# A change to a kernel

A Trainium2 kernel in Tile for eight cores. Each change is traced through the code before it is run; then its result is given, and at the end why.

## The inputs

From the reference program:

~~~python
kernel_name = 'mk_xattn_ffn_d1_seqx_r8_d7d099'
_drawn_inputs = setup_float32
def setup_float32(seed: int=0):
    np.random.seed(seed)
    _w = jnp.asarray
    def _rec_inputs():
        import jax
        import jax.numpy as jnp
        _rk = jax.random.key(0)
        x = 7.22e-05 + 1 * jax.random.normal(jax.random.fold_in(_rk, 1), (64, 64, 256), jnp.float32)
        _lenS = 64 - jax.random.randint(jax.random.fold_in(_rk, 7), (64,), 0, max(1, 64 // 4) + 1, jnp.int32)
        _lenS2 = 64 - jax.random.randint(jax.random.fold_in(_rk, 8), (64,), 0, max(1, 64 // 4) + 1, jnp.int32)
        _ctx_512P = jax.random.normal(jax.random.fold_in(_rk, 11), (64, 16, 64), jnp.float32)
        _ctx_512c = jax.random.dirichlet(jax.random.fold_in(_rk, 511), 0.3 * jnp.ones((16,), jnp.float32), (64, 64))
        _ctx_512t = jnp.einsum('bsk,bkd->bsd', _ctx_512c, _ctx_512P)
        _ctx_512t = _ctx_512t * jax.lax.rsqrt(jnp.mean(jnp.square(_ctx_512t)) + 1e-12) * 0.953939
        ctx_512 = -0.000514642 + 1.00011 * (_ctx_512t + 0.3 * jax.random.normal(jax.random.fold_in(_rk, 611), (64, 64, 64), jnp.float32))
        return (x, ctx_512)
    x, ctx_512 = _rec_inputs()
    def _L0_xattn_setup():
        import jax, jax.numpy as jnp
        import numpy as np
        B, S, E = (2, 256, 256)
        QH, KVH = (32, 8)
        D = E // QH
        G = QH // KVH
        DROPOUT = 1.0
        key = jax.random.key(0)
        k1, k2, k3 = jax.random.split(key, 3)
        q = jax.random.normal(k1, (B, S, E), dtype=jnp.float32)
        k = jax.random.normal(k2, (B, S, E // G), dtype=jnp.float32)
        v = jax.random.normal(k3, (B, S, E // G), dtype=jnp.float32)
        return {'q': q, 'k': k, 'v': v}
    _L0_xattn_all = _L0_xattn_setup()
    _L0_xattn_in = {k: v for k, v in _L0_xattn_all.items() if k in ()}
    del _L0_xattn_all
    def _L0_ffn_setup():
        import jax, jax.numpy as jnp
        import numpy as np
        HIDDEN = 256
        INTER = 96
        N_EXPERTS = 32
        TOP_K = 8
        key = jax.random.key(0)
        k = jax.random.split(key, 5)
        s = 1.0 / np.sqrt(HIDDEN)
        return {'hidden_states': jax.random.normal(k[0], (1, 128, HIDDEN), jnp.float32), 'gate_w': jax.random.normal(k[1], (HIDDEN, N_EXPERTS), jnp.float32) * s, 'w_gate': jax.random.normal(k[2], (N_EXPERTS, HIDDEN, INTER), jnp.float32) * s, 'w_up': jax.random.normal(k[3], (N_EXPERTS, HIDDEN, INTER), jnp.float32) * s, 'w_down': jax.random.normal(k[4], (N_EXPERTS, INTER, HIDDEN), jnp.float32) * (1.0 / np.sqrt(INTER))}
    _L0_ffn_all = _L0_ffn_setup()
    _L0_ffn_in = {k: v for k, v in _L0_ffn_all.items() if k in ('gate_w', 'w_gate', 'w_up', 'w_down')}
    del _L0_ffn_all
    return {'x': x, 'ctx_512': ctx_512, 'L0_ffn_gate_w': _L0_ffn_in['gate_w'], 'L0_ffn_w_gate': _L0_ffn_in['w_gate'], 'L0_ffn_w_up': _L0_ffn_in['w_up'], 'L0_ffn_w_down': _L0_ffn_in['w_down']}
def setup_float32(seed=0):
    import zlib
    import numpy as np
    out = dict(_drawn_inputs(seed))
    spreads = {}
    factors = {}
    for name, (base, spread) in spreads.items():
        noise = np.random.default_rng([zlib.crc32(name.encode()), seed]).standard_normal(out[name].shape)
        drawn = base * np.exp(spread * noise) if base else spread * noise
        out[name] = jnp.asarray(drawn.astype(out[name].dtype))
    for name, factor in factors.items():
        out[name] = (out[name] * factor).astype(out[name].dtype)
    return out
def setup_inputs():
    return {k: jnp.asarray(v).astype(jnp.bfloat16) for k, v in setup_float32(0).items()}
~~~

## The kernel

This version passes the check below. Lines that stand in the diff are not repeated here, as marked.

~~~python
import numpy as np
import ml_dtypes
import concourse.bass as bass
from concourse import mybir
F32 = mybir.dt.float32
BF16 = mybir.dt.bfloat16
# ... lines 7 to 12 stand in the diff
CAP = 2048
# ... lines 14 to 31 stand in the diff
    x, ctx = ins["x"], ins["ctx_512"]
    gw_d, wg_d, wu_d, wd_d = (ins["L0_ffn_gate_w"], ins["L0_ffn_w_gate"],
                              ins["L0_ffn_w_up"], ins["L0_ffn_w_down"])
# ... lines 35 to 106 stand in the diff
            nc.vector.bn_aggr(mv[:], s6[:])
            ve = st.tile([128, 1], F32, name="ve")
# ... lines 109 to 176 stand in the diff
                    for c in range(2):
# ... lines 178 to 300 stand in the diff
~~~

## The check

Each version is built for the chip and then run in the instruction-level simulator with its race detector on. The run must end, and the outputs must be finite and agree with the reference within bounds. A version can fail by a data race, a semaphore race, a deadlock, NaN or inf, wrong values, a read of memory that it has not written, or a refusal by the build. The simulator fills memory that was never written with NaN and refuses most reads of bytes that still belong to an earlier tile. Tile gives a tile its slot at its first write; tiles of one tag take their slots in the order in which the code first writes them, while other ready work may be reordered; a deadlock over slots is found when the kernel is built. The race detector takes semaphore waits and drains, with what follows from them, as order. Queue order serves between TensorE's matmuls and transposes, except in the row-tile case below; on another engine it does not order a compute instruction's write after an earlier compute instruction's read, whatever the distance. It also counts as data races, when nothing orders them, two engines on one PSUM bank and 32-partition quadrant, reads included; two matmuls from different row tiles of one tiling mode into one bank and quadrant; and two Pool instructions in which different Q7 cores both read or both write the same 16 partitions, the cores being counted from each operand's start partition. A wait on an engine's compute instruction covers its earlier compute instructions. Most reads of SBUF or PSUM bytes last written under another tensor's name are refused, padding included.

## Change 1, to the kernel above

~~~diff
--- before.py
+++ after.py
@@ -7,6 +7,7 @@
 ALU = mybir.AluOpType
 ACTF = mybir.ActivationFunctionType
 AX = mybir.AxisListType
+ENG = mybir.EngineType
 NC = 8
 NT = 4
 E = 32
@@ -14,18 +15,25 @@
 SCALE = 1.0 / float(np.sqrt(8.0))
 def input_shard_spec():
     ax = ("core_a", "core_b", "hbm")
-    return {"x": (ax, None, None), "ctx_512": (ax, None, None)}
+    return {
+        "L0_ffn_w_gate": (ax, None, None),
+        "L0_ffn_w_up": (ax, None, None),
+        "L0_ffn_w_down": (ax, None, None),
+    }
 def _consts():
     ident = np.eye(128, dtype=np.float32)
     upper = np.triu(np.ones((128, 128), np.float32), 1)
     ones = np.ones((128, 128), np.float32)
+    mall = np.zeros((128, 128), np.float32)
+    mall[::16, :] = 1.0
+    before = np.zeros((128, 8), np.float32)
+    for r in range(8):
+        before[16 * r, r + 1:] = 1.0
     selh = np.zeros((128, 16, 2, 64), np.float32)
     for p in range(128):
         h = p % 32
         selh[p, h // 2, h % 2, :] = 1.0
-    tbl = np.zeros((128, 16), np.float32)
-    tbl[:, :8] = 1.0
-    a = np.concatenate([ident, upper, ones, selh.reshape(128, 2048), tbl], 1)
+    a = np.concatenate([ident, selh.reshape(128, 2048), upper, ones, mall, before], 1)
     return a.astype(ml_dtypes.bfloat16)
 def kernel(tc, ins, outs):
     nc = tc.nc
@@ -35,72 +43,67 @@
     out = outs[0]
     cdram = nc.inline_tensor(_consts(), name="kconsts")
     groups = [list(range(8))]
-    pid = nc.vector.partition_id()
+    pid_sp = nc.sync.partition_id()
     with (
         tc.sbuf_pool(name="big", bufs=1) as big,
         tc.sbuf_pool(name="work", bufs=2) as work,
-        tc.sbuf_pool(name="st", bufs=2) as st,
+        tc.sbuf_pool(name="st", bufs=4) as st,
+        tc.psum_pool(name="ps", bufs=7) as ps,
+        tc.psum_pool(name="pacc", bufs=1) as pacc,
     ):
         xs = big.tile([128, NT, 256], BF16, name="xs")
-        xv = x[:, :, :].rearrange("(t two) s f -> (two s) t f", two=2)
-        for t in range(NT):
-            nc.sync.dma_start(out=xs[:, t, :], in_=xv[:, t, :])
         cs = big.tile([128, NT, 64], BF16, name="cs")
-        nc.scalar.dma_start(out=cs[:], in_=ctx[:, :, :].rearrange("(t two) s f -> (two s) t f", two=2))
-        con = big.tile([128, 128 * 3 + 2048 + 16], BF16, name="con")
-        nc.scalar.dma_start(out=con[:, 0:128], in_=cdram[:, 0:128])
-        cv = big.tile([128, 8, 64], BF16, name="cv")
-        cvv = ctx[:, :, :].rearrange("b s f -> s b f")
-        nc.scalar.dma_start(out=cv[0:64], in_=cvv)
-        nc.scalar.dma_start(out=cv[64:128], in_=cvv)
-        nc.scalar.dma_start(out=con[:, 128:], in_=cdram[:, 128:])
+        cv = big.tile([128, NT, 2, 64], BF16, name="cv")
+        NCON = 128 + 2048 + 384 + 8
+        con = big.tile([128, NCON], BF16, name="con")
         ident = con[:, 0:128]
-        upper = con[:, 128:256]
-        ones = con[:, 256:384]
-        selh = con[:, 384:384 + 2048].rearrange("p (h c) -> p h c", h=16)
-        tblc = con[:, 384 + 2048:]
+        selh = con[:, 128:128 + 2048].rearrange("p (h c) -> p h c", h=16)
+        upper = con[:, 2176:2304]
+        ones = con[:, 2304:2432]
+        mall = con[:, 2432:2560]
+        before = con[:, 2560:2568]
         gw = big.tile([128, 2, E], BF16, name="gw")
-        nc.sync.dma_start(out=gw[:], in_=gw_d[:, :].rearrange("(p j) e -> p j e", j=2))
-        wgr = big.tile([128, E, 2, 96], BF16, name="wgr")
-        wur = big.tile([128, E, 2, 96], BF16, name="wur")
-        wg = big.tile([128, 8, 2, 3, 128], BF16, name="wg")
-        wu = big.tile([128, 8, 2, 3, 128], BF16, name="wu")
-        wd = big.tile([128, 8, 3, 256], BF16, name="wd")
-        for q in range(8):
-            es = slice(4 * q, 4 * q + 4)
-            nc.sync.dma_start(out=wgr[:, es].rearrange("p e j i -> p e (j i)"),
-                              in_=wg_d[es, :, :].rearrange("e (p j) i -> p e (j i)", j=2))
-            nc.sync.dma_start(out=wur[:, es].rearrange("p e j i -> p e (j i)"),
-                              in_=wu_d[es, :, :].rearrange("e (p j) i -> p e (j i)", j=2))
-        for el in range(4):
-            for m in range(3):
-                nc.sync.dma_start(
-                    out=wd[32 * el:32 * el + 32, :, m, :],
-                    in_=wd_d[:, :, :].rearrange("(q el) (m i) h -> el m i q h", el=4, m=3)[el, m])
+        wgr = big.tile([128, 4, 2, 96], BF16, name="wgr")
+        wur = big.tile([128, 4, 2, 96], BF16, name="wur")
+        wds = big.tile([128, 3, 256], BF16, name="wds")
+        snd = [big.tile([128, 2, 2, 128], BF16, name=f"snd{m}") for m in range(3)]
+        wgu = [big.tile([128, NC, 2, 2, 128], BF16, name=f"wgu{m}") for m in range(3)]
+        wd = big.tile([128, NC, 3, 256], BF16, name="wd")
+        cz = big.tile([128, 4, NT, 8, 4, 8], BF16, name="cz")
+        vb = big.tile([128, 8, 8, 2, 9], BF16, name="vb")
         mhalf = big.tile([128, 1], F32, name="mhalf")
-        nc.gpsimd.memset(mhalf[:], -0.5)
-        cz = big.tile([128, NT, 4, 8, 4, 8], BF16, name="cz")
-        nc.vector.memset(cz[:], 0.0)
-        vb = big.tile([128, 8, 8, 2, 9], BF16, name="vb")
-        nc.gpsimd.memset(vb[:], 0.0)
-        nc.gpsimd.memset(vb[0:64, :, :, 0, 8:9], 1.0)
-        nc.gpsimd.memset(vb[64:128, :, :, 1, 8:9], 1.0)
-        for t in range(NT):
-            for g in range(4):
-                nc.gpsimd.tensor_copy(cz[:, t, g, :, g, :], cs[:, t, :].rearrange("p (k d) -> p k d", k=8))
-        nc.gpsimd.tensor_copy(vb[0:64, :, :, 0, 0:8], cv[0:64].rearrange("p b (k d) -> p b k d", k=8))
-        nc.gpsimd.tensor_copy(vb[64:128, :, :, 1, 0:8], cv[64:128].rearrange("p b (k d) -> p b k d", k=8))
-        for q in range(8):
-            for raw, w in ((wgr, wg), (wur, wu)):
-                for j in range(2):
-                    nc.gpsimd.tensor_copy(w[:, q, j].rearrange("p m (e i) -> p e m i", e=4),
-                                          raw[:, 4 * q:4 * q + 4, j, :].rearrange("p e (m i) -> p e m i", m=3))
+        mpid = big.tile([128, 128], BF16, name="mpid")
         x1 = big.tile([128, NT, 256], F32, name="x1")
         xT = big.tile([128, 2, 512], BF16, name="xT")
-        h = big.tile([128, 8, 3, 512], BF16, name="h")
-        wbc = big.tile([128, 8, 512], BF16, name="wbc")
-        lg = big.tile([128, NT, E], F32, name="lg")
-        def layernorm(src, dst):
+        h = big.tile([128, 3, NC, 512], BF16, name="h")
+        wbc = big.tile([128, NC, 512], BF16, name="wbc")
+        mk = big.tile([128, NT, E], BF16, name="mk")
+        wgt = big.tile([128, NT, E], F32, name="wgt")
+        fin = [big.tile([128, NC, 256], BF16, name=f"fin{t}") for t in range(NT)]
+        rcnt = [big.tile([128, E], BF16, name=f"rcnt{i}") for i in range(3)]
+        xv = x[:, :, :].rearrange("(t r two) s f -> r (two s) t f", t=NT, two=2)
+        cvw = ctx[:, :, :].rearrange("(t r two) s f -> r (two s) t f", t=NT, two=2)
+        cvv = ctx[:, :, :].rearrange("(t r two) s f -> r s t two f", t=NT, two=2)
+        nc.scalar.dma_start(out=con[:, 0:128], in_=cdram[:, 0:128])
+        nc.scalar.dma_start(out=wgr[:].rearrange("p e j i -> p e (j i)"),
+                            in_=wg_d[:, :, :].rearrange("e (p j) i -> p e (j i)", j=2))
+        nc.scalar.dma_start(out=wur[:].rearrange("p e j i -> p e (j i)"),
+                            in_=wu_d[:, :, :].rearrange("e (p j) i -> p e (j i)", j=2))
+        nc.sync.dma_start(out=xs[:, 0:1], in_=xv[bass.ds(pid_sp, 1), :, 0:1, :].rearrange("a p t f -> (a p) t f"))
+        nc.sync.dma_start(out=cs[:], in_=cvw[bass.ds(pid_sp, 1)].rearrange("a p t f -> (a p) t f"))
+        nc.sync.dma_start(out=xs[:, 1:4], in_=xv[bass.ds(pid_sp, 1), :, 1:4, :].rearrange("a p t f -> (a p) t f"))
+        nc.scalar.dma_start(out=con[:, 128:NCON], in_=cdram[:, 128:NCON])
+        for k in range(2):
+            for t in range(NT):
+                nc.sync.dma_start(out=cv[64 * k:64 * k + 64, t],
+                                  in_=cvv[bass.ds(pid_sp, 1), :, t].rearrange("a s two f -> (a s) two f"))
+        nc.sync.dma_start(out=gw[:], in_=gw_d[:, :].rearrange("(p j) e -> p j e", j=2))
+        for el in range(4):
+            nc.scalar.dma_start(out=wds[32 * el:32 * el + 32],
+                                in_=wd_d[:, :, :].rearrange("el (m i) h -> el i m h", m=3)[el])
+        def bank(dt=F32, cols=512):
+            return ps.tile([128, cols], dt, name="bk", tag="bk")
+        def ln_stats(src):
             s6 = st.tile([128, 6], F32, name="s6")
             nc.vector.bn_stats(s6[:], src)
             mv = st.tile([128, 2], F32, name="mv")
@@ -109,68 +112,96 @@
             nc.vector.tensor_scalar(out=ve[:], in0=mv[:, 1:2], scalar1=1e-5, scalar2=None, op0=ALU.add)
             rs = st.tile([128, 1], F32, name="rs")
             nc.gpsimd.tensor_tensor(out=rs[:], in0=ve[:], in1=mhalf[:], op=ALU.pow)
-            nc.vector.tensor_scalar(out=dst, in0=src, scalar1=mv[:, 0:1], scalar2=rs[:],
+            return mv, rs
+        def ln_apply(dst, src, s):
+            nc.vector.tensor_scalar(out=dst, in0=src, scalar1=s[0][:, 0:1], scalar2=s[1][:],
                                     op0=ALU.subtract, op1=ALU.mult)
         with (
-            tc.psum_pool(name="ap", bufs=4) as ap,
-            tc.psum_pool(name="gp", bufs=4) as gp,
+            tc.collective(replica_groups=groups, sems=11,
+                          shared_outs=[w[:] for w in wgu] + [wd[:]] + [f[:] for f in fin] + [r[:] for r in rcnt]) as cc,
+            tc.manual_schedule(engines={ENG.PE, ENG.DVE, ENG.Activation, ENG.Pool}),
         ):
-            def bank(dt=F32, cols=512):
-                return ap.tile([128, cols], dt, name="bk", tag="bk")
-            def attention(t):
-                xn = work.tile([128, 256], BF16, name="xn")
-                layernorm(xs[:, t, :], xn[:])
+            sem = list(cc.sems)
+            def send(dst, src, pat):
+                s = sem.pop(0)
+                inc = cc.remote_dma_broadcast_einops(dst, src, remote_sem=s, repeat=pat)
+                return lambda: cc.wait_inc(s, inc, acquire=[dst])
+            A = [dict() for _ in range(NT)]
+            def czcopy(t0, t1):
+                for g in range(4):
+                    nc.vector.tensor_copy(cz[:, g, t0:t1, :, g, :].rearrange("p t k d -> p (t k) d"),
+                                          cs[:, t0:t1, :].rearrange("p t (k d) -> p (t k) d", k=8))
+            def K(t):
                 kps = bank(BF16, 1024)
-                kv4 = kps[:].rearrange("p (c b g n) -> p c b g n", c=2, b=2, g=4)
+                kv = kps[:].rearrange("p (c b g n) -> p c b g n", c=2, b=2, g=4)
                 for c in range(2):
                     for g in range(4):
-                        nc.tensor.transpose(kv4[:, c, :, g, :],
-                                            cz[:, t, g, 4 * c:4 * c + 4].rearrange("p k g d -> p (k g d)"), ident)
-                KB = work.tile([128, 2, 2, 4, 64], BF16, name="KB")
+                        nc.tensor.transpose(kv[:, c, :, g, :],
+                                            cz[:, g, t, 4 * c:4 * c + 4].rearrange("p k g d -> p (k g d)"), ident)
+                KB = big.tile([128, 2, 2, 4, 64], BF16, name=f"KB{t}")
                 nc.scalar.copy(KB[:].rearrange("p c b g n -> p (c b g n)"), kps[:])
+                A[t]["KB"] = KB
+            def L(t):
+                xn = work.tile([128, 256], BF16, name="xn")
+                ln_apply(xn[:], xs[:, t, :], A[t]["s"])
                 qps = bank(BF16, 1024)
                 for c in range(2):
                     nc.tensor.transpose(qps[:, c * 128:c * 128 + 128], xn[:, c * 128:c * 128 + 128], ident)
-                qT = work.tile([128, 2, 128], BF16, name="qT")
+                qT = big.tile([128, 2, 128], BF16, name=f"qT{t}")
                 nc.scalar.copy(qT[:].rearrange("p c n -> p (c n)"), qps[:, 0:256])
+                A[t]["qT"] = qT
+            def Smm(t):
+                qT, KB = A[t]["qT"], A[t]["KB"]
                 sc = [bank() for _ in range(4)]
                 for c in range(2):
                     for b in range(2):
                         for r in range(4):
                             rr = slice(32 * r, 32 * r + 32)
-                            nc.tensor.matmul(sc[r][64 * b:64 * b + 64, 256 * c:256 * c + 256].rearrange("p (g n) -> p g n", g=4),
-                                             lhsT=qT[rr, c, 64 * b:64 * b + 64], rhs=KB[rr, c, b],
+                            nc.tensor.matmul(sc[r][64 * b:64 * b + 64, 256 * c:256 * c + 256],
+                                             lhsT=qT[rr, c, 64 * b:64 * b + 64],
+                                             rhs=KB[rr, c, b].rearrange("p g n -> p (g n)"),
                                              start=True, stop=True, tile_position=(32 * r, 64 * b))
-                nm = work.tile([128, 2, 4, 4], BF16, name="nm")
-                for r in range(4):
-                    nc.vector.tensor_reduce(out=nm[:, :, r, :], in_=sc[r][:].rearrange("p (c g n) -> p c g n", c=2, g=4),
+                A[t]["sc"] = sc
+                A[t]["nm"] = work.tile([128, 2, 4, 4], BF16, name="nm")
+            def Sred(t, rs):
+                for r in rs:
+                    nc.vector.tensor_reduce(out=A[t]["nm"][:, :, r, :],
+                                            in_=A[t]["sc"][r][:].rearrange("p (c g n) -> p c g n", c=2, g=4),
                                             axis=AX.X, op=ALU.max, negate=True)
+            def Sm(t):
                 nmr = work.tile([128, 4, 32], BF16, name="nmr")
-                nc.vector.tensor_copy(nmr[:], nm[:].rearrange("p c r g -> p (c r g)").unsqueeze(1).broadcast_to([128, 4, 32]))
+                nc.vector.tensor_copy(nmr[:], A[t]["nm"][:].rearrange("p c r g -> p (c r g)").unsqueeze(1).broadcast_to([128, 4, 32]))
                 mps = bank(BF16, 1024)
                 nc.tensor.transpose(mps[:, 0:128], nmr[:].rearrange("p r h -> p (r h)"), ident)
                 mT = work.tile([128, 128], BF16, name="mT")
                 nc.scalar.copy(mT[:], mps[:, 0:128])
-                st_ = [bank() for _ in range(4)]
+                A[t]["mT"] = mT
+            def T(t):
+                qT, KB, mT = A[t]["qT"], A[t]["KB"], A[t]["mT"]
+                sb = [bank() for _ in range(4)]
                 for b in range(2):
                     for c in range(2):
                         for j in range(2):
                             o = ((b * 2 + c) * 2 + j) * 64
                             for r in range(4):
                                 rr = slice(32 * r, 32 * r + 32)
-                                nc.tensor.matmul(st_[r][:, o:o + 64], lhsT=KB[rr, c, b, 2 * j:2 * j + 2, :].rearrange("p g n -> p (g n)"),
+                                nc.tensor.matmul(sb[r][:, o:o + 64],
+                                                 lhsT=KB[rr, c, b, 2 * j:2 * j + 2, :].rearrange("p g n -> p (g n)"),
                                                  rhs=qT[rr, c, 64 * b:64 * b + 64], start=True, stop=False,
                                                  tile_position=(32 * r, 0))
                             for r in range(4):
                                 rr = slice(32 * r, 32 * r + 32)
-                                nc.tensor.matmul(st_[r][:, o:o + 64], lhsT=selh[rr, 8 * c + 2 * r + j, :],
+                                nc.tensor.matmul(sb[r][:, o:o + 64], lhsT=selh[rr, 8 * c + 2 * r + j, :],
                                                  rhs=mT[rr, 64 * b:64 * b + 64], start=False, stop=True,
                                                  tile_position=(32 * r, 0))
-                P = []
+                A[t]["sb"] = sb
+            def X(t):
+                A[t]["P"] = []
                 for r in range(4):
                     pr = work.tile([128, 2, 2, 2, 64], BF16, name=f"P{r}")
-                    nc.scalar.activation(pr[:].rearrange("p b c j n -> p (b c j n)"), st_[r][:], ACTF.Exp, scale=SCALE)
-                    P.append(pr)
+                    nc.scalar.activation(pr[:].rearrange("p b c j n -> p (b c j n)"), A[t]["sb"][r][:], ACTF.Exp, scale=SCALE)
+                    A[t]["P"].append(pr)
+            def Vmm(t):
                 av = bank()
                 avv = av[:, 0:288].rearrange("p (h n) -> p h n", n=18)
                 for r in range(4):
@@ -178,123 +209,255 @@
                         for j in range(2):
                             for b in range(2):
                                 nc.tensor.matmul(avv[64 * b:64 * b + 64, 8 * c + 2 * r + j, :],
-                                                 lhsT=P[r][:, b, c, j, :],
+                                                 lhsT=A[t]["P"][r][:, b, c, j, :],
                                                  rhs=vb[:, 2 * t + b, 4 * c + r].rearrange("p g n -> p (g n)"),
                                                  start=True, stop=True, tile_position=(0, 64 * b))
-                avh = av[:, 0:288].rearrange("p (h n) -> p h n", n=9)
+                A[t]["av"] = av
+            def Vnorm(t):
+                avh = A[t]["av"][:, 0:288].rearrange("p (h n) -> p h n", n=9)
                 rc = st.tile([128, 32], F32, name="rc")
                 nc.vector.reciprocal(rc[:], avh[:, :, 8])
                 at = work.tile([128, 32, 8], F32, name="at")
                 nc.vector.tensor_tensor(out=at[:], in0=avh[:, :, 0:8], in1=rc[:].unsqueeze(2).broadcast_to([128, 32, 8]), op=ALU.mult)
                 nc.vector.tensor_tensor(out=x1[:, t, :], in0=at[:].rearrange("p h d -> p (h d)"), in1=xs[:, t, :], op=ALU.add)
+                A[t]["s2"] = ln_stats(x1[:, t, :])
+            def Vx(t):
                 xn2 = work.tile([128, 256], BF16, name="xn2")
-                layernorm(x1[:, t, :], xn2[:])
+                ln_apply(xn2[:], x1[:, t, :], A[t]["s2"])
                 tps = bank(BF16, 1024)
                 for j in range(2):
                     nc.tensor.transpose(tps[:, j * 128:j * 128 + 128], xn2[:].rearrange("p (a j) -> p j a", j=2)[:, j, :], ident)
                 nc.scalar.copy(xT[:, :, 128 * t:128 * t + 128], tps[:, 0:256].rearrange("p (j n) -> p j n", j=2))
+            def Lg(t):
                 lps = bank()
                 for j in range(2):
                     nc.tensor.matmul(lps[:, 0:E], lhsT=xT[:, j, 128 * t:128 * t + 128], rhs=gw[:, j, :],
                                      start=(j == 0), stop=(j == 1))
-                nc.vector.tensor_copy(lg[:, t, :], lps[:, 0:E])
-            def ffn1(half, steps):
-                ts_ = slice(256 * half, 256 * half + 256)
-                for s in steps:
-                    g = gp.tile([128, 512], F32, name="gu", tag="gu")
-                    u = gp.tile([128, 512], F32, name="gu", tag="gu")
-                    for w, ps in ((wg, g), (wu, u)):
-                        for k in range(2):
-                            q, m = divmod(2 * s + k, 3)
-                            for j in range(2):
-                                nc.tensor.matmul(ps[:, 256 * k:256 * k + 256],
-                                                 lhsT=w[:, q, j, m],
-                                                 rhs=xT[:, j, ts_], start=(j == 0), stop=(j == 1))
-                    sg = work.tile([128, 512], BF16, name="sg")
-                    nc.scalar.activation(sg[:], g[:], ACTF.Silu)
-                    hv = h[:].rearrange("p q m n -> p (q m) n")[:, 2 * s:2 * s + 2, ts_]
-                    nc.vector.tensor_tensor(out=hv, in0=sg[:].rearrange("p (k n) -> p k n", k=2),
-                                            in1=u[:].rearrange("p (k n) -> p k n", k=2), op=ALU.mult)
-            for t in range(4):
-                attention(t)
-            mk = big.tile([128, NT, E], BF16, name="mk")
-            wgt = big.tile([128, NT, E], F32, name="wgt")
-            for t in range(NT):
+                l = lps[:, 0:E]
                 t8 = st.tile([128, 8], F32, name="t8")
-                nc.vector.max(out=t8[:], in_=lg[:, t, :])
+                nc.vector.max(out=t8[:], in_=l)
+                d = st.tile([128, E], F32, name="d")
+                nc.vector.tensor_scalar(out=d[:], in0=l, scalar1=t8[:, 0:1], scalar2=None, op0=ALU.subtract)
                 z = st.tile([128, E], F32, name="z")
-                nc.vector.match_replace(out=z[:], in_to_replace=t8[:], in_values=lg[:, t, :], imm_value=-3.0e38)
-                nc.vector.tensor_tensor(out=mk[:, t, :], in0=z[:], in1=lg[:, t, :], op=ALU.not_equal)
-                nmx = st.tile([128, 1], F32, name="nmx")
-                nc.vector.tensor_scalar(out=nmx[:], in0=t8[:, 0:1], scalar1=-1.0, scalar2=None, op0=ALU.mult)
-                ex = st.tile([128, E], F32, name="ex")
-                nc.scalar.activation(ex[:], lg[:, t, :], ACTF.Exp, bias=nmx[:])
+                nc.vector.match_replace(out=z[:], in_to_replace=t8[:], in_values=l, imm_value=-3.0e38)
+                nc.vector.tensor_tensor(out=mk[:, t, :], in0=z[:], in1=l, op=ALU.not_equal)
+                th = st.tile([128, E], F32, name="th")
+                nc.scalar.activation(th[:], d[:], ACTF.Tanh, scale=0.5)
+                A[t]["th"] = th
+            def Wt(t):
+                th = A[t]["th"]
+                om = st.tile([128, E], F32, name="om")
+                nc.vector.tensor_scalar(out=om[:], in0=th[:], scalar1=-1.0, scalar2=1.0, op0=ALU.mult, op1=ALU.add)
+                nc.vector.reciprocal(om[:], om[:])
                 pm = st.tile([128, E], F32, name="pm")
+                nc.vector.scalar_tensor_tensor(out=pm[:], in0=th[:], scalar=1.0, in1=om[:], op0=ALU.add, op1=ALU.mult)
+                pk = st.tile([128, E], F32, name="pk")
                 den = st.tile([128, 1], F32, name="den")
-                nc.vector.scalar_tensor_tensor(out=pm[:], in0=ex[:], scalar=1.0, in1=mk[:, t, :], op0=ALU.mult, op1=ALU.mult, accum_out=den[:])
+                nc.vector.scalar_tensor_tensor(out=pk[:], in0=pm[:], scalar=1.0, in1=mk[:, t, :], op0=ALU.mult, op1=ALU.mult, accum_out=den[:])
                 rd = st.tile([128, 1], F32, name="rd")
                 nc.vector.reciprocal(rd[:], den[:])
-                nc.vector.tensor_scalar(out=wgt[:, t, :], in0=pm[:], scalar1=rd[:], scalar2=None, op0=ALU.mult)
-            cps = bank()
-            for t in range(NT):
-                nc.tensor.matmul(cps[:, 0:E], lhsT=ones, rhs=mk[:, t, :], start=(t == 0), stop=(t == NT - 1))
-            cnt = big.tile([128, E], F32, name="cnt")
-            nc.vector.tensor_copy(cnt[:], cps[:, 0:E])
-            allc = big.tile([128, NC, E], F32, name="allc")
-            with tc.collective(replica_groups=groups, shared_outs=[allc[:]], sems=1) as cc:
-                inc = cc.remote_dma_broadcast_einops(allc[:], cnt[:], remote_sem=cc.sems[0], repeat="R p f -> S p R f")
-                cc.wait_inc(cc.sems[0], inc, acquire=[allc[:]])
-            for s in range(12):
-                ffn1(0, [s])
-            for s in range(12):
-                ffn1(1, [s])
-            am = st.tile([128, NC, E], F32, name="am")
-            nc.vector.tensor_tensor(out=am[:], in0=allc[:], in1=tblc[:, bass.ds(8 - pid, 8)].unsqueeze(2).broadcast_to([128, NC, E]), op=ALU.mult)
-            off = st.tile([128, E], F32, name="off")
-            nc.vector.tensor_reduce(out=off[:], in_=am[:].rearrange("p r e -> p e r"), axis=AX.X, op=ALU.add)
-            pps = bank()
-            ppv = pps[:, 0:128].rearrange("p (t e) -> p t e", t=NT)
-            for t in range(NT):
-                for t2 in range(t):
-                    nc.tensor.matmul(ppv[:, t, :], lhsT=ones, rhs=mk[:, t2, :], start=(t2 == 0), stop=False)
-                nc.tensor.matmul(ppv[:, t, :], lhsT=upper, rhs=mk[:, t, :], start=(t == 0), stop=True)
-            pos = st.tile([128, NT, E], F32, name="pos")
-            nc.vector.tensor_tensor(out=pos[:], in0=ppv, in1=off[:].unsqueeze(1).broadcast_to([128, NT, E]), op=ALU.add)
-            wf = big.tile([128, NT, E], BF16, name="wf")
-            nc.vector.scalar_tensor_tensor(out=wf[:].rearrange("p t e -> p (t e)"), in0=pos[:].rearrange("p t e -> p (t e)"), scalar=float(CAP),
-                                           in1=wgt[:].rearrange("p t e -> p (t e)"), op0=ALU.is_lt, op1=ALU.mult)
-            wrep = big.tile([128, NT, E, 32], BF16, name="wrep")
-            nc.gpsimd.tensor_copy(wrep[:].rearrange("p t e i -> p (t e) i"),
-                                  wf[:].rearrange("p t e -> p (t e)").unsqueeze(2).broadcast_to([128, NT * E, 32]))
-            for q in range(8):
-                wps = bank()
-                for t in range(NT):
-                    nc.tensor.matmul(wps[:, 128 * t:128 * t + 128], lhsT=wrep[:, t, 4 * q:4 * q + 4, :].rearrange("p e i -> p (e i)"),
-                                     rhs=ident, start=True, stop=True)
-                nc.scalar.copy(wbc[:, q, :], wps[:])
-        hw = big.tile([128, 8, 3, 512], BF16, name="hw")
-        for half in range(2):
-            hs = slice(256 * half, 256 * half + 256)
-            for q in range(8):
-                nc.vector.tensor_tensor(out=hw[:, q, :, hs], in0=h[:, q, :, hs],
-                                        in1=wbc[:, q, hs].unsqueeze(1).broadcast_to([128, 3, 256]), op=ALU.mult)
-        fin = big.tile([128, NT, NC, 256], BF16, name="fin")
-        with (
-            tc.psum_pool(name="dp", bufs=1) as dp,
-            tc.collective(replica_groups=groups, shared_outs=[fin[:]], sems=NT) as cc,
-        ):
-            for t in range(NT):
-                acc = dp.tile([128, 256], F32, name=f"acc{t}")
+                wo = wgt[:, t, :]
+                if t < 2:
+                    wf = st.tile([128, E], BF16, name="wf")
+                    A[t]["wf"] = wf
+                    wo = wf[:]
+                nc.vector.tensor_scalar(out=wo, in0=pk[:], scalar1=rd[:], scalar2=None, op0=ALU.mult)
+            waits = {}
+            def Cnt(i):
+                cps = bank()
+                tl = [0, 1] if i == 0 else [i + 1]
+                for k, t in enumerate(tl):
+                    nc.tensor.matmul(cps[:, 0:E], lhsT=ones, rhs=mk[:, t, :], start=(k == 0), stop=(k == len(tl) - 1))
+                cn = st.tile([128, E], BF16, name="cn")
+                nc.scalar.copy(cn[:], cps[:, 0:E])
+                waits[i] = send(rcnt[i][:], cn[0:16, :], "R p f -> S (R p) f")
+            def Pos(t):
+                if t == 2:
+                    waits[0]()
+                waits[t - 1]()
+                pp = bank()
+                po = pp[:, 0:E]
+                nc.tensor.matmul(po, lhsT=upper, rhs=mk[:, t, :], start=True, stop=False)
+                nc.tensor.matmul(po, lhsT=mall, rhs=rcnt[0][:], start=False, stop=False)
+                if t == 3:
+                    nc.tensor.matmul(po, lhsT=mall, rhs=rcnt[1][:], start=False, stop=False)
+                nc.tensor.matmul(po, lhsT=mpid[:], rhs=rcnt[t - 1][:], start=False, stop=True)
+                wf = st.tile([128, E], BF16, name="wf")
+                nc.vector.scalar_tensor_tensor(out=wf[:], in0=po, scalar=float(CAP), in1=wgt[:, t, :], op0=ALU.is_lt, op1=ALU.mult)
+                A[t]["wf"] = wf
+            def Wr(t):
+                wrep = work.tile([128, E, 32], BF16, name="wrep")
+                nc.gpsimd.tensor_copy(wrep[:], A[t]["wf"][:].unsqueeze(2).broadcast_to([128, E, 32]))
+                A[t]["wrep"] = wrep
+            def Wb(t):
+                for k in range(2):
+                    wp = bank()
+                    for q in range(4):
+                        qq = 4 * k + q
+                        nc.tensor.matmul(wp[:, 128 * q:128 * q + 128],
+                                         lhsT=A[t]["wrep"][:, 4 * qq:4 * qq + 4, :].rearrange("p e i -> p (e i)"),
+                                         rhs=ident, start=True, stop=True)
+                    nc.scalar.copy(wbc[:, 4 * k:4 * k + 4, 128 * t:128 * t + 128], wp[:].rearrange("p (q n) -> p q n", q=4))
+            def F(t, s):
+                ts_ = slice(128 * t, 128 * t + 128)
+                m, q0 = s // 2, 4 * (s % 2)
+                gb, ub = bank(), bank()
+                for k, b_ in ((0, gb), (1, ub)):
+                    for q in range(4):
+                        for j in range(2):
+                            nc.tensor.matmul(b_[:, 128 * q:128 * q + 128], lhsT=wgu[m][:, q0 + q, k, j, :],
+                                             rhs=xT[:, j, ts_], start=(j == 0), stop=(j == 1))
+                sg = work.tile([128, 512], BF16, name="sg", tag="sg", bufs=3)
+                nc.scalar.activation(sg[:], gb[:], ACTF.Silu)
+                nc.vector.tensor_tensor(out=h[:, m, q0:q0 + 4, ts_], in0=sg[:].rearrange("p (q n) -> p q n", q=4),
+                                        in1=ub[:].rearrange("p (q n) -> p q n", q=4), op=ALU.mult)
+            def W(t, m):
+                ts_ = slice(128 * t, 128 * t + 128)
+                nc.vector.tensor_tensor(out=h[:, m, :, ts_], in0=h[:, m, :, ts_], in1=wbc[:, :, ts_], op=ALU.mult)
+            def Dmm(t):
+                ts_ = slice(128 * t, 128 * t + 128)
+                acc = pacc.tile([128, 256], F32, name="acc")
                 n = 0
-                for q in range(8):
-                    for m in range(3):
-                        nc.tensor.matmul(acc[:], lhsT=hw[:, q, m, 128 * t:128 * t + 128], rhs=wd[:, q, m, :],
-                                         start=(n == 0), stop=(n == 23))
+                for m in range(3):
+                    for q in range(8):
+                        nc.tensor.matmul(acc[:], lhsT=h[:, m, q, ts_], rhs=wd[:, q, m, :], start=(n == 0), stop=(n == 23))
                         n += 1
+                A[t]["acc"] = acc
+            ov = out[:, :, :].rearrange("(t r two) s f -> t (two s) r f", t=NT, two=2)
+            def Do(t):
                 ot = big.tile([128, 256], BF16, name=f"ot{t}")
-                nc.vector.tensor_tensor(out=ot[:], in0=acc[:], in1=x1[:, t, :], op=ALU.add)
-                inc = cc.remote_dma_broadcast_einops(fin[:, t], ot[:], remote_sem=cc.sems[t], repeat="R p f -> S p R f")
-                cc.wait_inc(cc.sems[t], inc, acquire=[fin[:, t]])
-        ov = out[:, :, :].rearrange("(r t two) s f -> t (two s) r f", r=NC, t=NT)
-        for t in range(NT):
-            nc.sync.dma_start(out=ov[t], in_=fin[:, t])
+                nc.vector.tensor_tensor(out=ot[:], in0=A[t]["acc"][:], in1=x1[:, t, :], op=ALU.add)
+                send(fin[t][:], ot[:], "R p f -> S p R f")()
+                nc.sync.dma_start(out=ov[t], in_=fin[t][:])
+            nc.gpsimd.memset(mhalf[:], -0.5)
+            nc.vector.memset(cz[:], 0.0)
+            A[0]["s"] = ln_stats(xs[:, 0, :])
+            czcopy(0, 1)
+            K(0)
+            L(0)
+            wl = []
+            for m in range(3):
+                for k, raw in ((0, wgr), (1, wur)):
+                    nc.gpsimd.tensor_copy(snd[m][:, k].rearrange("p j (e i) -> p j e i", e=4),
+                                          raw[:, :, :, 32 * m:32 * m + 32].rearrange("p e j i -> p j e i"))
+                wl.append(send(wgu[m][:], snd[m][:], "R p k j c -> S p R k j c"))
+                if m == 0:
+                    for t in range(1, NT):
+                        A[t]["s"] = ln_stats(xs[:, t, :])
+            nc.gpsimd.memset(vb[:], 0.0)
+            nc.gpsimd.memset(vb[0:64, :, :, 0, 8:9], 1.0)
+            nc.gpsimd.memset(vb[64:128, :, :, 1, 8:9], 1.0)
+            for k in range(2):
+                pp_ = slice(64 * k, 64 * k + 64)
+                nc.gpsimd.tensor_copy(vb[pp_, :, :, k, 0:8], cv[pp_].rearrange("p t b (k d) -> p (t b) k d", k=8))
+            wl.append(send(wd[:], wds[:], "R p m h -> S p R m h"))
+            pidp = nc.gpsimd.partition_id()
+            nc.gpsimd.tensor_copy(mpid[:], before[:, bass.ds(pidp, 1)].broadcast_to([128, 128]))
+            Smm(0)
+            czcopy(1, 4)
+            K(1)
+            L(1)
+            Sred(0, range(4))
+            Sm(0)
+            T(0)
+            Smm(1)
+            X(0)
+            Sred(1, range(4))
+            Sm(1)
+            K(2)
+            K(3)
+            L(2)
+            Vmm(0)
+            Vnorm(0)
+            T(1)
+            L(3)
+            X(1)
+            Vx(0)
+            for w in wl:
+                w()
+            Smm(2)
+            F(0, 0)
+            Lg(0)
+            Sred(2, range(0, 2))
+            Vmm(1)
+            F(0, 1)
+            Vnorm(1)
+            Wt(0)
+            Wr(0)
+            F(0, 2)
+            Sred(2, range(2, 4))
+            Vx(1)
+            F(0, 3)
+            Sm(2)
+            Wb(0)
+            F(0, 4)
+            T(2)
+            Lg(1)
+            F(0, 5)
+            X(2)
+            Smm(3)
+            Wt(1)
+            Wr(1)
+            Sred(3, range(0, 2))
+            F(1, 0)
+            W(0, 0)
+            Cnt(0)
+            Sred(3, range(2, 4))
+            Sm(3)
+            W(0, 1)
+            T(3)
+            F(1, 1)
+            X(3)
+            W(0, 2)
+            Vmm(2)
+            F(1, 2)
+            Vnorm(2)
+            Dmm(0)
+            F(1, 3)
+            Vx(2)
+            Do(0)
+            Wb(1)
+            F(1, 4)
+            Lg(2)
+            Vmm(3)
+            F(1, 5)
+            Wt(2)
+            Cnt(1)
+            F(2, 0)
+            W(1, 0)
+            F(2, 1)
+            W(1, 1)
+            Vnorm(3)
+            W(1, 2)
+            F(2, 2)
+            Dmm(1)
+            Vx(3)
+            F(2, 3)
+            Pos(2)
+            Wr(2)
+            Lg(3)
+            Do(1)
+            F(2, 4)
+            Cnt(2)
+            Wt(3)
+            Wb(2)
+            F(2, 5)
+            F(3, 0)
+            W(2, 0)
+            F(3, 1)
+            W(2, 1)
+            Pos(3)
+            Wr(3)
+            F(3, 2)
+            W(2, 2)
+            Dmm(2)
+            F(3, 3)
+            Wb(3)
+            Do(2)
+            F(3, 4)
+            W(3, 0)
+            F(3, 5)
+            W(3, 1)
+            W(3, 2)
+            Dmm(3)
+            Do(3)
~~~

### Trace

**1. Hunks, in order.**
- a: `ENG` alias.
- b: shards the three expert weights (4 experts per core) and replicates `x` and `ctx`. Constants are re-laid with `mall` and `before`.
- c: `partition_id` moves to sync, and `st` gets `bufs=4`. PSUM becomes `ps` 7 plus `pacc` 1. Also new: buffers `snd`, `wgu`, `wd`, `fin`, `rcnt`, `mpid`; `cz` g-major; batch order `(t r two)`.
- d: `ln_stats`/`ln_apply` split, one collective with `sems=11`, manual schedule on four engines, attention cut into stages.
- e: softmax through Tanh, counts exchanged through `rcnt`, FFN per 128 tokens, in-place `W`, output per t, then the written order.

**2. Constants.** Columns: 128 + 2048 + 3·128 + 8 = 2568 = `NCON`. The slices 2176:2304, 2304:2432, 2432:2560 and 2560:2568 match the concatenation order ident, selh, upper, ones, mall, before. `cdram[:, 128:NCON]` fills all of the second part.

**3. Are the dynamic loads legal and right?** With b = 16t + 2r + two, `(two s)` merges because two steps 64 rows. In `xv[bass.ds(pid_sp, 1), :, 0:1, :]` the a step is 128 rows, which merges with p. In `cvv[...]`, `(a s)` joins an a step of 8192 to s with 64·64 = 4096. The steps disagree, but a has size 1, so the address set is unaffected. Whether the builder's rearrange skips a size-1 axis is not printed; some doubt stays. `cv` is filled for both halves and four t, and `vb` index `2t + b` matches `p (t b) k d`.

**4. Expert weights.** `snd[m]` is p,k,j,(e i), and wgu[m] receives p R k j c. F takes `wgu[m][:, q0 + q, k, j, :]`, so partition (e i) of h slot q is expert 4q+e. `wrep[:, 4qq:4qq+4]` gives the same partition order in `wbc`, and `wds[32*el...]` gives (el i) in `wd`. Hidden is p·2+j in weights, `gw` and `xn2`. All agree.

**5. Semaphores.** `sem.pop(0)` runs for wgu 3, wd 1, Cnt 3, Do 4 = 11, equal to `sems=11`. Each is used once, so no wait can be met by another transfer's increment. `wl` waits precede F(0,0). `waits[0]` and `waits[1]` are called in Pos(2), `waits[2]` in Pos(3). Do waits immediately before its output DMA. Every core sends before it waits, in the same order, and no send depends on a later wait.

**6. Capacity.** Tokens with t<2 number 2·16·64 = 2048, so a position is at most 2047 and `is_lt` 2048 always holds; `Wt` may write `wf` directly. For t=2: local `upper`, all cores' rcnt[0] (tiles 0 and 1), and lower cores' rcnt[1], selected by `mpid`. For t=3: rcnt[0] and rcnt[1] through `mall`, rcnt[2] through `mpid`. Row 16r is one copy of core r's count, and `before[16 * r, r + 1:]` selects r < pid. Counts reach 256, exact in BF16. All 128 rows of rcnt are written by 8·16.

**7. Softmax weights.** th = tanh(d/2), and (1+th)/(1−th) = exp(d). d ≤ 0 keeps 1−th ≥ 1, so no division by zero. `mk` still picks the top 8.

**8. Does the PSUM pool deadlock?** T(0) holds four banks and Smm(1) wants four with seven slots. Its fourth waits for `sb[0]`, read by X(0) on ScalarE. X(0) needs only T(0), and ScalarE's prior work is `mT`. It opens. T(2) with Lg(1) and F(0,5) is 4+1+2 = 7. Smm(2) with F(0,0) and Lg(0) is also 7, and Sred(2, 0:2) then releases two. T(3) with F(1,1) makes 6.

**9. Would long-lived banks block?** Vmm(3)'s `av` outlives F(1,5), Cnt(1), F(2,0) and F(2,1), seven later tiles, before Vnorm(3). `sc[2]` of Smm(2) likewise spans F(0,1) and F(0,2). A strict rotation would make F(2,1) wait on Vnorm(3), which sits behind F(2,1)'s own multiply on VectorE. Slots come from a free pool, though, and the earlier gb/ub/cps are released by then: live count is av + 2 + 2 = 5. It closes on that allocation, with the count well under seven.

**10. Other slots.** P tiles: X(2) follows Vmm(0), X(3) follows Vmm(1), so two suffice. `mv`: four statistics sets, and the fifth (Vnorm(0)) reuses the set consumed in L(0). The later ones follow L(1), L(2), L(3). `acc` has one slot: Do(t) precedes each Dmm(t+1). `wrep`: at most two live.

**11. Bank conflicts and flags.** Row tiles r write separate tiles `sc[r]` and `sb[r]`; a reused bank first waits for the reader, which waited for its writers. gb goes to ScalarE, ub to VectorE, different banks. In T each start/accumulate pair on `sb[r]` closes before the next start clears that bank's bits; as the Trainium skill's PSUM page states, cleared bits leave data intact. F and `po` likewise never interleave two open groups in one bank.

**12. Order of data.** W(0,·) follows Wb(0) and F(0,0..5), and Dmm(0) follows W(0,2). W(1,0) follows Wb(1), W(2,0) follows Wb(2), and W(2,2) follows F(2,5). W(3,2) follows F(3,5), and Dmm(3) follows that. `cz` is memset before each czcopy, and K(1) follows czcopy(1,4). `mhalf` is memset before the first pow.

**13. Pool overlaps.** `vb` is memset whole, then from partition 64, which changes the Q7 core counted for those rows. Tile tracks the write-after-write on one tile and issues the needed waits. PSUM is never a Pool operand: `wrep`, `snd`, `vb` and `mpid` are SBUF.

**14. Space.** Main SBUF items: wgu 24,576, h 24,576, fin 16,384, wd 12,288, and cz, wbc and the KBs 8,192 each. The total is near 130 KiB plus about 25 KiB of work tiles, far below about 208 KiB. PSUM is 7 + 1 = 8 banks.

**15. Weighing.** No certain fault was found. The riskiest new access is F(2,1)'s bank while `av` of t=3 is held; allocation from a free pool closes it, with five live banks. Remaining doubt lies in builder acceptance of the size-1 merge and the partition-placed `S (R p) f` transfer. The forecast is a pass.

Verdict before the run: it passes the check (chance of passing: 76 in 100).

### Result

The version passed the check.

## Why change 1 passed

A near version failed with a data race:

~~~text
concourse.bass_interp.WorkerRaceCondition: Worker process crashed during simulation: 1 (exit code 1), 2 (exit code 1), 3 (exit code 1), 4 (exit code 1), 5 (exit code 1), 6 (exit code 1), 7 (exit code 1), 8 (exit code 1)
Worker 1 raised bass_rust.RaceCondition: Multi-core race on rcnt0_140: prior op issued by core 0, current op issued by core 0 (detected on core 0)
READ(rcnt0_140) without proper synchronization with prior op WRITE(rcnt0_140) that updates collective_4_88 to 2, but this READ only waited on collective_4_88 >= 0.
[cut]
~~~

From that version to this one:

~~~diff
--- before.py
+++ after.py
@@ -273,4 +273,6 @@
                 waits[i] = send(rcnt[i][:], cn[0:16, :], "R p f -> S (R p) f")
             def Pos(t):
+                if t == 2:
+                    waits[0]()
                 waits[t - 1]()
                 pp = bank()
~~~

`Pos(2)` reads two exchanged counts. The matmul with `lhsT=mall, rhs=rcnt[0][:]` needs the counts of tiles 0 and 1 from all eight cores, and the one with `lhsT=mpid[:]` reads `rcnt[1]`. The line `waits[t - 1]()` covers only `rcnt[1]` at t = 2 and `rcnt[2]` at t = 3. By that line alone `waits[0]` is never called. The pair `if t == 2:` / `waits[0]()` closes the gap.

The deciding rule comes from the tools' settled facts. As called here, `wait_inc` only declares the coming count, and this core's later accesses to the buffers in `acquire=` wait for it. Since `acquire=[dst]` names one `rcnt[i]`, declaring `rcnt[1]` orders nothing about `rcnt[0]`.

The near version lacks just those two lines. Its message names a READ of `rcnt0_140` that waited for `collective_4_88 >= 0`, against a WRITE that raises it to 2, one sender's share of the 16. The reader is likely the `mall` matmul in `Pos(2)`, as the message does not name the instruction. The second read of `rcnt[0]`, in `Pos(3)`, is written after the same declaration and so is covered too.

On a chip. No chip run of this version is shown, and a pass in the simulator leaves that open.

The trace in hindsight. Step 5 decided it: it found that `waits[0]` and `waits[1]` are both called in `Pos(2)`, and step 6 listed the reads of `rcnt[0]` that the first of them serves. The trace never said that dropping `waits[0]` would leave those reads unordered, and step 15 ranked a PSUM bank as the riskiest access instead. One detail of step 1 is false: it lists `wd` and `fin` among the new buffers, while the removed lines show that the kernel already had both, `wd` with the same shape. Nothing later rests on it.

The recounts hold: 2568 constant columns, 11 semaphores, 2048 early tokens, seven tiles between `Vmm(3)` and `Vnorm(3)`, and about 130 KiB of main SBUF tiles.

Step 3 left the size-1 merge to the builder and step 15 the `S (R p) f` transfer; the build accepted both. Step 9 rested on free-pool slot allocation, and the build found no slot deadlock. Step 13 rested on waits issued by Tile; the detector reported no race.

To carry over. When a change exchanges several buffers through `wait_inc`, list for each received buffer its first read and the earlier call that names that buffer in `acquire=`; an indexed call such as `waits[t - 1]()` can skip one buffer entirely.
